# A change to a kernel

A Trainium2 kernel in raw Bass. Each change is traced through the code before it is run; then its result is given, and at the end why.

## The inputs

The reference program's inputs, by name, type and shape:

~~~text
x: float32 [128, 32, 256]
ctx_1024: float32 [128, 257, 256]
L0_xattn_Wq: float32 [256, 256]
L0_xattn_bq: float32 [256]
L0_xattn_Wk: float32 [256, 256]
L0_xattn_bk: float32 [256]
L0_xattn_Wv: float32 [256, 256]
L0_xattn_bv: float32 [256]
L0_xattn_Wo: float32 [256, 256]
L0_xattn_bo: float32 [256]
L0_attn_in_w: float32 [512, 256]
L0_attn_in_b: float32 [512]
L0_attn_conv_w: float32 [512, 1, 3]
L0_attn_conv_b: float32 [512]
L0_attn_x_proj_w: float32 [80, 512]
L0_attn_x_proj_b: float32 [80]
L0_attn_dt_w: float32 [512, 64]
L0_attn_dt_b: float32 [512]
L0_attn_A_log: float32 [512, 16]
L0_attn_D_param: float32 [512]
L0_attn_out_w: float32 [256, 512]
L0_attn_out_b: float32 [256]
L0_ffn_w_gate: float32 [1024, 256]
L0_ffn_w_up: float32 [1024, 256]
L0_ffn_w_down: float32 [256, 1024]
~~~

## The kernel

This version passes the check below. Parts that the changes do not touch are left out, as marked.

~~~python
import concourse.bass as bass
from concourse import mybir
from contextlib import ExitStack
SEQS, LEN, DIM, KEYS = 128, 32, 256, 257
INNER, STATES, RANK, HIDDEN = 512, 16, 64, 1024
P = 128
BLOCKS = 8
TOK = SEQS * LEN // BLOCKS
BSEQ = SEQS // BLOCKS
GROUPS = TOK // P
GSEQ = P // LEN
HALVES = DIM // P
TILES = INNER // P
KT = HIDDEN // P
CHUNK = 2
CPT = STATES // CHUNK
SLOTS = TILES * CPT
BG = 4
EPS = 1e-5
MAGIC = 12582912.0
SCALE = DIM ** -0.5
XROWS = RANK + STATES
PAIRED = (1, 4, 7)
A, B, C, D, E, F = range(6)
DT_BANK = (D, E, F, D)
CAP = 60.0
RING = 4
LEAD = {"scalar": 1, "gpsimd": 1, "vector": 0, "tensor": -1}
def _agenda():
    post = [(1, "y_last", 0), (2, "out_proj", 0), (3, "out_proj", 1), (3, "x2", 0), (4, "x2", 1), (4, "stats3", 0),
            (5, "norm3", 0), (7, "x_max", 0), (7, "scale_x", 0), (8, "round_x", 0), (8, "x_turn", 0),
            (9, "x_evac", 0)]
    for g in range(GROUPS):
        at = 10 + 4 * g
        post += [(at, "up", 2 * g), (at, "tanh", 2 * g), (at + 1, "gate", 2 * g),
                 (at + 1, "up", 2 * g + 1), (at + 1, "tanh", 2 * g + 1), (at + 2, "gate", 2 * g + 1),
                 (at + 2, "h_max", g), (at + 3, "scale_h", g), (at + 4, "round_h", g), (at + 4, "h_turn", g),
                 (at + 5, "h_evac", g), (at + 6, "down", g), (at + 7, "finish", g)]
    pre = [(1, "stats1", 0), (2, "norm1", 0), (4, "key_bias", 0), (4, "turn1", 0), (5, "evac1", 0),
           (5, "query", 0), (6, "q_evac", 0)]
    for g in range(GROUPS):
        at = 7 + 2 * g
        pre += [(at, "score", g), (at + 1, "s_max", g), (at + 1, "exp", g), (at + 1, "last_key", g),
                (at + 2, "p_turn", g), (at + 2, "p_sum", g), (at + 2, "p_evac", g), (at + 3, "attend", g),
                (at + 3, "z_evac", g), (at + 4, "z_turn", g), (at + 4, "zt_evac", g)]
    pre += [(18, "attn_out", 0), (18, "attn_out", 1), (18, "x1", 0), (19, "x1", 1), (19, "stats2", 0),
            (20, "norm2", 0), (22, "turn2", 0), (22, "evac2", 0)]
    for m, (a, b, c) in enumerate(((22, 23, 23), (23, 23, 24), (24, 24, 25), (24, 25, 25))):
        pre += [(a, "mix_in", m), (b, "h_evac_u", m), (c, "conv", m)]
    pre += [(24, "tanh_u", 0), (25, "silu", 0), (26, "tanh_u", 1), (26, "silu", 1), (27, "x_proj", 0),
            (27, "x_dbl", 0), (28, "dt", 0), (28, "cap", 0), (29, "softplus", 0), (29, "delta", 0),
            (29, "b_load", 0), (29, "b_load", 1), (30, "b_load", 2), (30, "dt", 1), (30, "cap", 1),
            (31, "softplus", 1), (31, "b_load", 3), (31, "delta", 1)]
    return {slot: [("post", p, g) for t, p, g in post if min(t, SLOTS - 1) == slot] +
                  [("pre", p, g) for t, p, g in sorted(pre, key=lambda e: e[0]) if t == slot]
            for slot in range(SLOTS)}
AGENDA = _agenda()
def perceiver_layer(nc, t, out):
    f32, bf16 = mybir.dt.float32, mybir.dt.bfloat16
    ALU, ACT, AX = mybir.AluOpType, mybir.ActivationFunctionType, mybir.AxisListType
    ctx = ExitStack()
    with ctx:
        def sb(name, shape, dt=f32):
            return ctx.enter_context(nc.sbuf_tensor(name, shape, dt))
        per_block = {}
        def sem(name, per):
            s = ctx.enter_context(nc.semaphore(name))
            per_block[id(s)] = (s, per)
            return s
        def reach(eng, s, block, count):
            value = block * per_block[id(s)][1] + count
            if not isinstance(value, int) or value > 0:
                eng.wait_ge(s, value)
        def after(eng, s, block, count):
            if count > 0:
                reach(eng, s, block, count)
        ident = sb("ident", [P, P])
        ident_b = sb("ident_b", [P, P], bf16)
        own_seq = sb("own_seq", [P, GSEQ])
# ... lines 80 to 101 left out
        pw = sb("pw", [P, GROUPS])
        x_in = [sb(f"x_in{i}", [P, GROUPS, DIM]) for i in range(2)]
        res = sb("res", [P, GROUPS, DIM])
        u = [sb(f"u{i}", [P, TILES, TOK]) for i in range(2)]
        delta = sb("delta", [P, TILES, TOK])
        w = sb("w", [P, TILES, TOK])
        brep = sb("brep", [P, STATES, TOK])
        y = sb("y", [P, TILES, TOK])
        decay = [sb(f"decay{i}", [P, CHUNK, BSEQ, LEN]) for i in range(2)]
        state = [sb(f"state{i}", [P, CHUNK, TOK]) for i in range(RING)]
        keys_t = [sb(f"keys_t{i}", [P, GSEQ, HALVES, KEYS]) for i in range(2)]
        keys_n = sb("keys_n", [P, GSEQ, 2, DIM])
        keys_l = sb("keys_l", [GSEQ, DIM])
        xn_t = sb("xn_t", [P, HALVES, TOK])
        q_t = sb("q_t", [P, HALVES, TOK])
        xn = sb("xn", [P, GROUPS, DIM])
        z_t = xn[:, :, :].rearrange("p g d -> p (g d)").rearrange("p (h t) -> p h t", h=HALVES)
        probs = [sb(f"probs{i}", [P, KEYS]) for i in range(2)]
        p_last = sb("p_last", [P, GSEQ])
        p_t = sb("p_t", [P, 2, P])
        pl_t = sb("pl_t", [GSEQ, P])
        z = sb("z", [P, DIM])
        h_pad = [sb(f"h_pad{i}", [P, BSEQ, LEN + 2]) for i in range(2)]
        tanh_u = q_t
        x_dbl = sb("x_dbl", [XROWS, TOK])
        junk = z
        xq_t = sb("xq_t", [P, HALVES, TOK], bf16)
        sg = sb("sg", [P, HIDDEN])
        hid = sb("hid", [P, HIDDEN])
        hq = sb("hq", [P, HIDDEN], bf16)
        xn3 = hid[:, :].rearrange("p (g d) -> p g d", g=GROUPS)
        xq = hq[:, :].rearrange("p (g d) -> p g d", g=GROUPS)
        hq_t = sb("hq_t", [P, KT, P], bf16)
        raw = [sb(f"raw{k}", [P, GROUPS, 6]) for k in range(3)]
        mv = [sb(f"mv{k}", [P, GROUPS, 2]) for k in range(3)]
        ve = [sb(f"ve{k}", [P, GROUPS]) for k in range(3)]
        rstd = [sb(f"rstd{k}", [P, GROUPS]) for k in range(3)]
# ... lines 139 to 149 left out
        hm = sb("hm", [P, GROUPS])
        ht = sb("ht", [P, GROUPS])
        hr = sb("hr", [P, GROUPS])
        sh = sb("sh", [P, GROUPS])
        beta = sb("beta", [P, GROUPS])
        wait_v = sb("wait_v", [P, 1])
        wait_p = sb("wait_p", [P, 1])
        hs = sb("hs", [P, GROUPS])
        hs127 = sb("hs127", [P, GROUPS])
        acc = ctx.enter_context(nc.psum_tensor("acc", [P, 2, TOK], f32))
        bank = ctx.enter_context(nc.psum_tensor("bank", [P, 6, TOK], f32))
        turned = bank[:, C, :].bitcast(bf16)
        stage = brep[:, :, :].rearrange("p n t -> p (n t)")
# ... lines 163 to 179 left out
        prep_p = sem("prep_p", 0)
# ... lines 181 to 191 left out
        rstd_ready = [sem(f"rstd_ready{k}", 1) for k in range(3)]
        xn_ready = [sem(f"xn_ready{k}", GROUPS) for k in range(3)]
# ... lines 194 to 204 left out
        probs_ready = sem("probs_ready", GROUPS)
        rsum_ready = sem("rsum_ready", GROUPS)
        p_last_ready = sem("p_last_ready", GROUPS)
        p_turned = sem("p_turned", GROUPS)
# ... lines 209 to 226 left out
        delta_ready = sem("delta_ready", TILES)
        w_done = sem("w_done", TILES)
        decay_ready = sem("decay_ready", SLOTS)
        input_ready = sem("input_ready", SLOTS)
        scan_done = sem("scan_done", SLOTS)
# ... lines 232 to 249 left out
        hid_ready = sem("hid_ready", 2 * GROUPS)
# ... lines 251 to 260 left out
        block = ctx.enter_context(nc.Block())
        def slots(engine, j, pre, scan, post):
            for slot in range(SLOTS):
                at = slot + LEAD[engine]
                if at < 0 and post:
                    yield "chunk", j - 2, at + SLOTS
                if 0 <= at < SLOTS and scan:
                    yield "chunk", j - 1, at
                if at >= SLOTS and pre:
                    yield "chunk", j, at - SLOTS
                for stage, part, g in AGENDA[slot]:
                    if stage == "post" and post:
                        yield part, j - 2, g
                    if stage == "pre" and pre:
                        yield part, j, g
        def phases(phase, eng):
            phase(0, 0, True, False, False)
            phase(1, 1, True, True, False)
            with eng.Fori(1, BLOCKS // 2) as i:
                phase(2 * i, 0, True, True, True)
                phase(2 * i + 1, 1, True, True, True)
            phase(BLOCKS, 0, False, True, True)
            phase(BLOCKS + 1, 1, False, False, True)
        @block.sync
        def _(sp):
            sp.dma_start(ident[:, :], t["ident"]).then_inc(w_loaded, 16)
            sp.dma_start(own_seq[:, :], t["own_seq"]).then_inc(w_loaded, 16)
            sp.dma_start(wq_s, t["Wq"]).then_inc(w_loaded, 16)
            sp.dma_start(wk_s, t["Wk"]).then_inc(w_loaded, 16)
            sp.dma_start(wv_s, t["Wv"]).then_inc(w_loaded, 16)
            sp.dma_start(o_w[:, :, :], t["WoT"]).then_inc(w_loaded, 16)
            for i, n in enumerate(("bq", "bk", "bv")):
                sp.dma_start(bias_s[:, i, :], t[n]).then_inc(w_loaded, 16)
            sp.dma_start(vo_row[:, :], t["bo"].partition_broadcast(P)).then_inc(w_loaded, 16)
            sp.dma_start(ob_row[:, :], t["out_b"].partition_broadcast(P)).then_inc(w_loaded, 16)
            sp.dma_start(in_w[:, :, :], t["in_wT"]).then_inc(w_loaded, 16)
            sp.dma_start(xp_w[:, :, :], t["x_proj_wT"]).then_inc(w_loaded, 16)
            sp.dma_start(dt_w[:, :], t["dt_wT"]).then_inc(w_loaded, 16)
            sp.dma_start(out_w[:, :, :], t["out_wT"]).then_inc(w_loaded, 16)
            sp.dma_start(cols[:, 0:7, :], t["cols"]).then_inc(w_loaded, 16)
            sp.dma_start(neg_a[:, :, :], t["A_log"]).then_inc(w_loaded, 16)
            sp.dma_start(xp_b[:, :], t["x_proj_b"]).then_inc(w_loaded, 16)
            sp.dma_start(ffn_f[0], t["w_gateT"]).then_inc(f_loaded, 16)
            sp.dma_start(ffn_f[1], t["w_upT"]).then_inc(f_loaded, 16)
            sp.dma_start(ffn_f[2], t["w_downT0"]).then_inc(f_loaded, 16)
            sp.dma_start(ffn_f[3], t["w_downT1"]).then_inc(f_loaded, 16)
            def phase(j, par, pre, scan, post):
                def load_keys_t(g):
                    reach(sp, scores_done, j, g - 1)
                    sp.dma_start(keys_t[g % 2][:, :, :, :], t["keys_t"][j * GROUPS + g])\
                        .then_inc(keys_t_loaded[g % 2], 16)
                def load_keys_n(g):
                    reach(sp, z_done, j, g)
                    sp.dma_start(keys_n[:, :, :, :], t["keys_n"][j * GROUPS + g]).then_inc(keys_n_loaded, 16)
                    sp.dma_start(keys_l[:, :], t["keys_l"][j * GROUPS + g]).then_inc(keys_n_loaded, 16)
                if pre:
                    reach(sp, x1_stored, j - 2, 16)
                    sp.dma_start(x_in[par][:, :, :], t["x"][j]).then_inc(x_loaded, 16)
                if pre:
                    load_keys_t(0)
                    load_keys_t(1)
                    load_keys_n(0)
                    load_keys_t(2)
                    load_keys_n(1)
                    load_keys_t(3)
                    load_keys_n(2)
                    load_keys_n(3)
                    reach(sp, res_biased[1], j, 1)
                    sp.dma_start(t["x1_scratch"][j], x_in[par][:, :, :]).then_inc(x1_stored, 16)
                    reach(sp, x_dbl_ready, j, 1)
                    reach(sp, b_loaded[BG - 1], j - 1, 16)
                    sp.dma_start(t["b_scratch"], x_dbl[RANK:XROWS, :]).then_inc(b_stored, 16)
                if post:
                    reach(sp, out_ready, j - 2, GROUPS)
                    sp.dma_start(out[j - 2], res[:, :, :]).then_inc(out_stored, 16)
                    reach(sp, out_stored, j - 2, 16)
                if scan:
                    reach(sp, x1_stored, j - 1, 16)
                    sp.dma_start(res[:, :, :], t["x1_scratch"][j - 1]).then_inc(res_loaded, 16)
            phases(phase, sp)
            sp.wait_ge(out_stored, 16 * BLOCKS)
            sp.wait_ge(x1_stored, 16 * BLOCKS)
            sp.wait_ge(b_stored, 16 * BLOCKS)
        @block.gpsimd
        def _(pool):
            nc.gpsimd.memset(ones, 1.0).then_inc(prep_p, 1)
            nc.gpsimd.memset(eps4[:, :], EPS).then_inc(prep_p, 1)
            nc.gpsimd.memset(magic[:, :], MAGIC).then_inc(prep_p, 1)
            nc.gpsimd.memset(pw[:, :], -0.5).then_inc(prep_p, 1)
            for i in range(2):
                nc.gpsimd.memset(h_pad[i][:, :, :], 0.0).then_inc(prep_p, 1)
                nc.gpsimd.memset(decay[i][:, :, :, :], 0.0).then_inc(prep_p, 1)
            pool.wait_ge(prep_p, 8)
            pool.wait_ge(w_ready, 1)
            def norm(k, block_, src, dst):
                reach(pool, moments_ready[k], block_, GROUPS)
                nc.gpsimd.tensor_tensor(ve[k][:, :], mv[k][:, :, 1], eps4[:, :], ALU.add).then_inc(var_ready[k], 1)
                reach(pool, var_ready[k], block_, 1)
                nc.gpsimd.tensor_tensor(rstd[k][:, :], ve[k][:, :], pw[:, :], ALU.pow).then_inc(rstd_ready[k], 1)
                reach(pool, rstd_ready[k], block_, 1)
                nc.gpsimd.tensor_tensor(wait_p[:, :], pw[:, 0:1], pw[:, 0:1], ALU.add)
                for g in range(GROUPS):
                    nc.gpsimd.tensor_scalar(dst[:, g, :], src[:, g, :], mv[k][:, g, 0:1], rstd[k][:, g:g + 1],
                                            ALU.subtract, ALU.mult).then_inc(xn_ready[k], 1)
            def add_row(k, block_, x, row):
                nc.gpsimd.tensor_tensor(x[:, :, :], x[:, :, :], row[:, :].unsqueeze(1).to_broadcast((P, GROUPS, DIM)),
                                        ALU.add).then_inc(res_biased[k], 1)
            def phase(j, par, pre, scan, post):
                for part, b, g in slots("gpsimd", j, pre, scan, post):
                    if part == "chunk":
                        m, c = divmod(g, CPT)
                        if c == 0:
                            reach(pool, w_done, b, m + 1)
                        if m == 0:
                            reach(pool, b_loaded[c * CHUNK * BG // STATES], b, 16)
                        reach(pool, summed, b, g - RING + 1)
                        nc.gpsimd.tensor_tensor(
                            state[g % RING][:, :, :],
                            w[:, m, :].unsqueeze(1).to_broadcast((P, CHUNK, TOK)),
                            brep[:, c * CHUNK:(c + 1) * CHUNK, :], ALU.mult).then_inc(input_ready, 1)
                    elif part == "norm3":
                        norm(2, b, res, xn3)
                    elif part == "norm1":
                        norm(0, b, x_in[par], xn)
                        reach(pool, xn_ready[0], b, GROUPS)
                        add_row(0, b, x_in[par], vo_row)
                    elif part == "norm2":
                        norm(1, b, x_in[par], xn)
                        reach(pool, xn_ready[1], b, GROUPS)
                        add_row(1, b, x_in[par], ob_row)
                    elif part == "last_key":
                        reach(pool, probs_ready, b, g + 1)
                        if g >= 1:
                            reach(pool, p_turned, b, g)
                        nc.gpsimd.tensor_tensor(p_last[:, :], own_seq[:, :],
                                                probs[g % 2][:, KEYS - 1:KEYS].to_broadcast((P, GSEQ)),
                                                ALU.mult).then_inc(p_last_ready, 1)
            phases(phase, pool)
        @block.scalar
        def _(act):
            act.wait_ge(w_loaded, 16 * 18)
            nc.scalar.activation(neg_a[:, :, :], neg_a[:, :, :], ACT.Exp).then_inc(prep_a, 1)
            act.wait_ge(prep_a, 1)
            nc.scalar.activation(neg_a[:, :, :], neg_a[:, :, :], ACT.Copy, scale=-1.0).then_inc(prep_a, 1)
            act.wait_ge(w_ready, 1)
            act.wait_ge(prep_p, 8)
            def phase(j, par, pre, scan, post):
                for part, b, g in slots("scalar", j, pre, scan, post):
                    if part == "chunk":
                        m, c = divmod(g, CPT)
                        if c == 0:
                            reach(act, delta_ready, b, m + 1)
                        reach(act, scan_done, b, g - 1)
                        d = delta[:, m, :].rearrange("p (q l) -> p q l", l=LEN)[:, :, 1:LEN]
                        for i in range(CHUNK):
                            n = c * CHUNK + i
                            last = nc.scalar.activation(decay[g % 2][:, i, :, 1:LEN], d, ACT.Exp,
                                                        scale=neg_a[:, m, n:n + 1])
                        last.then_inc(decay_ready, 1)
                    elif part == "scale_x":
                        reach(act, alphas_ready, b, 3)
                        for i in range(GROUPS):
                            nc.scalar.activation(xn3[:, i, :], xn3[:, i, :], ACT.Identity, bias=magic[:, 0:1],
                                                 scale=sx[:, i:i + 1]).then_inc(x_scaled, 1)
                    elif part == "x_evac":
                        reach(act, xq_turned, b, 1)
                        nc.scalar.activation(xq_t[:, :, :].rearrange("p h t -> p (h t)"), turned,
                                             ACT.Copy).then_inc(xq_t_ready, 1)
                    elif part == "tanh":
                        reach(act, gate_done, b, g + 1)
                        after(act, hid_ready, b, g - 1)
                        nc.scalar.activation(sg[:, g % 2 * TOK:(g % 2 + 1) * TOK], bank[:, A, :], ACT.Tanh,
                                             scale=ag[:, g // 2:g // 2 + 1]).then_inc(gate_tanh, 1)
                    elif part == "scale_h":
                        reach(act, hscale_ready, b, g + 1)
                        nc.scalar.activation(hid[:, :], hid[:, :], ACT.Identity, bias=magic[:, 0:1],
                                             scale=sh[:, g:g + 1]).then_inc(h_scaled, 1)
                    elif part == "h_evac":
# ... lines 439 to 453 left out
                    elif part == "exp":
# ... lines 455 to 458 left out
                        nc.scalar.activation(probs[g % 2][:, :], bank[:, D, 0:KEYS], ACT.Exp,
                                             bias=ebias[:, g:g + 1], scale=SCALE,
                                             accum_out=esum[:, g:g + 1]).then_inc(probs_ready, 1)
                    elif part == "p_evac":
                        reach(act, p_turned, b, g + 1)
# ... lines 464 to 507 left out
                    elif part == "softplus":
                        lo, hi = (0, 3) if g == 0 else (3, 4)
                        reach(act, capped, b, hi)
                        nc.scalar.activation(w[:, lo:hi, :], w[:, lo:hi, :], ACT.Exp).then_inc(exp_done, 1)
                        reach(act, exp_done, b, g + 1)
                        nc.scalar.activation(w[:, lo:hi, :], w[:, lo:hi, :], ACT.Ln, bias=1.0).then_inc(log_ready, 1)
            phases(phase, act)
        @block.vector
        def _(dve):
            link_count = [0]
            def link(ins):
                link_count[0] += 1
                ins.then_inc(prep_v, 1)
                dve.wait_ge(prep_v, link_count[0])
            dve.wait_ge(w_loaded, 16 * 18)
            dve.wait_ge(prep_p, 8)
            nc.vector.tensor_copy(ident_b[:, :], ident[:, :])
            for i in range(2):
                nc.vector.tensor_scalar(bk_rep[:, i, :], ones, bias_s[:, 1, i:i + 1], None, ALU.mult)
                nc.vector.tensor_scalar(bv_rep[:, i, :], ones, bias_s[:, 2, i:i + 1], None, ALU.mult)
            link(nc.vector.tensor_tensor(cols[:, TAP_B, :], cols[:, TAP1, :], cols[:, IN_B, :], ALU.mult))
            link(nc.vector.tensor_tensor(cols[:, TAP_B, :], cols[:, TAP_B, :], cols[:, CONV_B, :], ALU.add))
# ... lines 530 to 550 left out
            for i, q, n in parts:
                link(nc.vector.tensor_scalar(ffn_f[i], ffn_f[i], inv_s[:, n:n + 1], MAGIC, ALU.mult, ALU.add))
                link(nc.vector.tensor_scalar(ffn_f[i], ffn_f[i], MAGIC, 1.0, ALU.subtract, ALU.min))
                link(nc.vector.tensor_scalar(q, ffn_f[i], -1.0, None, ALU.max))
            nc.vector.tensor_scalar(ffn_s[:, :], ffn_s[:, :], 1.0 / 127.0, None, ALU.mult).then_inc(w_ready, 1)
            dve.wait_ge(w_ready, 1)
            dve.wait_ge(prep_a, 2)
            def phase(j, par, pre, scan, post):
                def stats(k, block_, x):
                    for i in range(GROUPS):
                        nc.vector.bn_stats(raw[k][:, i, :], x[:, i, :]).then_inc(stats_done[k], 1)
                    reach(dve, stats_done[k], block_, GROUPS)
                    nc.vector.memset(wait_v[:, :], 0.0)
                    for i in range(GROUPS):
                        nc.vector.bn_aggr(mv[k][:, i, :], raw[k][:, i, :]).then_inc(moments_ready[k], 1)
                for part, b, g in slots("vector", j, pre, scan, post):
                    if part == "chunk":
                        m, c = divmod(g, CPT)
                        reach(dve, decay_ready, b, g + 1)
                        reach(dve, input_ready, b, g + 1)
                        st = state[g % RING][:, :, :]
                        flat = st.rearrange("p c t -> p (c t)")
                        nc.vector.tensor_tensor_scan(flat, decay[g % 2][:, :, :, :].rearrange("p c q l -> p (c q l)"),
                                                     flat, 0.0, ALU.mult, ALU.add).then_inc(scan_done, 1)
                        if c in PAIRED:
                            reach(dve, scan_done, b, g + 1)
                            nc.vector.tensor_tensor(st[:, 0, :], st[:, 0, :], st[:, 1, :], ALU.add).then_inc(paired, 1)
                        if c == 1 and m:
                            done = m - 1
                            reach(dve, summed, b, (done + 1) * CPT)
                            reach(dve, mixed, b - 1, 2)
                            nc.vector.scalar_tensor_tensor(y[:, done, :], u[1 - par][:, done, :],
                                                           cols[:, D_SKIP, done:done + 1], acc[:, done % 2, :],
                                                           ALU.mult, ALU.add).then_inc(y_ready, 1)
                    elif part == "x2":
                        reach(dve, mixed, b, g + 1)
                        if g == 0:
                            reach(dve, res_loaded, b, 16)
                        r = res[:, 2 * g:2 * g + 2, :].rearrange("p g d -> p (g d)")
                        nc.vector.tensor_tensor(r, bank[:, A + g, :], r, ALU.add).then_inc(x2_ready, 1)
                    elif part == "stats3":
                        reach(dve, x2_ready, b, 2)
                        stats(2, b, res)
                    elif part == "x_max":
                        reach(dve, xn_ready[2], b, GROUPS)
                        nc.vector.tensor_reduce(amx[:, :], xn3[:, :, :], AX.X, ALU.max, apply_absolute_value=True)\
                            .then_inc(xmax_done, 1)
                        reach(dve, xmax_done, b, 1)
                        nc.vector.tensor_scalar(amx[:, :], amx[:, :], 1e-5, None, ALU.max).then_inc(xclip_done, 1)
                        reach(dve, xclip_done, b, 1)
# ... lines 601 to 605 left out
                        reach(dve, xinv_done, b, 1)
                        nc.vector.tensor_scalar(sx[:, :], iax[:, :], 127.0, None, ALU.mult).then_inc(alphas_ready, 1)
                        reach(dve, alphas_ready, b, 2)
                        nc.vector.tensor_tensor(hs[:, :], ag[:, :], au[:, :], ALU.mult).then_inc(alphas_ready, 1)
                        nc.vector.scalar_tensor_tensor(hs127[:, :], ag[:, :], 127.0, au[:, :], ALU.mult, ALU.mult)\
                            .then_inc(alphas_ready, 1)
                        reach(dve, alphas_ready, b, 5)
                    elif part == "round_x":
                        reach(dve, x_scaled, b, GROUPS)
                        nc.vector.tensor_scalar(xq[:, :, :], xn3[:, :, :], MAGIC, 127.0, ALU.subtract, ALU.min)\
                            .then_inc(xq_ready, 1)
                    elif part == "gate":
                        reach(dve, gate_tanh, b, g + 1)
                        half = slice(g % 2 * TOK, (g % 2 + 1) * TOK)
                        nc.vector.scalar_tensor_tensor(sg[:, half], sg[:, half], 1.0, bank[:, A, :],
                                                       ALU.add, ALU.mult).then_inc(gated, 1)
                        reach(dve, gated, b, g + 1)
                        reach(dve, up_done, b, g + 1)
                        after(dve, hq_ready, b, g // 2)
                        nc.vector.tensor_tensor(hid[:, half], sg[:, half], bank[:, B, :], ALU.mult)\
                            .then_inc(hid_ready, 1)
                    elif part == "h_max":
                        reach(dve, hid_ready, b, 2 * g + 2)
                        nc.vector.tensor_reduce(hm[:, g:g + 1], hid[:, :], AX.X, ALU.max, apply_absolute_value=True)\
                            .then_inc(hmax_done, 1)
                        reach(dve, hmax_done, b, g + 1)
                        nc.vector.tensor_scalar(ht[:, g:g + 1], hm[:, g:g + 1], hs[:, g:g + 1], 1e-5,
                                                ALU.mult, ALU.max).then_inc(hclip_done, 1)
                        reach(dve, hclip_done, b, g + 1)
                        nc.vector.reciprocal(hr[:, g:g + 1], ht[:, g:g + 1]).then_inc(hinv_done, 1)
# ... lines 636 to 638 left out
                        nc.vector.tensor_scalar(sh[:, g:g + 1], hr[:, g:g + 1], hs127[:, g:g + 1], None,
                                                ALU.mult).then_inc(hscale_ready, 1)
                    elif part == "round_h":
                        reach(dve, h_scaled, b, g + 1)
# ... lines 643 to 645 left out
                    elif part == "finish":
                        reach(dve, down_done, b, g + 1)
                        reach(dve, beta_ready, b, g + 1)
                        nc.vector.scalar_tensor_tensor(res[:, g, :], bank[:, C, 0:DIM], beta[:, g:g + 1],
                                                       res[:, g, :], ALU.mult, ALU.add).then_inc(out_ready, 1)
                    elif part == "y_last":
                        reach(dve, summed, b, SLOTS)
                        nc.vector.scalar_tensor_tensor(y[:, TILES - 1, :], u[par][:, TILES - 1, :],
                                                       cols[:, D_SKIP, TILES - 1:TILES], acc[:, 1, :],
                                                       ALU.mult, ALU.add).then_inc(y_ready, 1)
                    elif part == "stats1":
                        reach(dve, x_loaded, b, 16)
                        stats(0, b, x_in[par])
                    elif part == "stats2":
                        reach(dve, x1_ready, b, 2)
                        stats(1, b, x_in[par])
                    elif part == "key_bias":
                        reach(dve, xn_ready[0], b, GROUPS)
                        for i in range(GROUPS):
                            reach(dve, kb_part, b, i)
                            nc.vector.scalar_tensor_tensor(junk[:, :], xn[:, i, :], 1.0, kb_row[:, :],
                                                           ALU.mult, ALU.mult, accum_out=kb[:, i:i + 1])\
                                .then_inc(kb_part, 1)
# ... lines 669 to 672 left out
                    elif part == "s_max":
# ... lines 674 to 679 left out
                            .then_inc(nmax_done, 1)
                        reach(dve, nmax_done, b, g + 1)
                        nc.vector.scalar_tensor_tensor(ebias[:, one], kb[:, one], SCALE, nmx[:, one],
                                                       ALU.mult, ALU.add).then_inc(ebias_ready, 1)
                    elif part == "p_sum":
                        reach(dve, probs_ready, b, g + 1)
                        nc.vector.reciprocal(rsum[:, g:g + 1], esum[:, g:g + 1]).then_inc(rsum_ready, 1)
                    elif part == "x1":
                        reach(dve, attn_done, b, g + 1)
                        if g == 0:
                            reach(dve, res_biased[0], b, 1)
                        r = x_in[par][:, 2 * g:2 * g + 2, :].rearrange("p g d -> p (g d)")
                        nc.vector.tensor_tensor(r, bank[:, D + g, :], r, ALU.add).then_inc(x1_ready, 1)
                    elif part == "conv":
                        ug = u[par][:, g, :].rearrange("p (q l) -> p q l", l=LEN)
                        reach(dve, h_ready, b, g + 1)
                        for i, (tap, at) in enumerate(((TAP0, 0), (TAP2, 2))):
                            reach(dve, conv_done, b, 2 * g + i)
                            nc.vector.scalar_tensor_tensor(ug, h_pad[g % 2][:, :, at:at + LEN], cols[:, tap, g:g + 1],
                                                           ug, ALU.mult, ALU.add).then_inc(conv_done, 1)
                    elif part == "silu":
                        reach(dve, tanh_done, b, g + 1)
                        uh = u[par][:, 2 * g:2 * g + 2, :].rearrange("p m t -> p (m t)")
                        nc.vector.scalar_tensor_tensor(uh, tanh_u[:, :, :].rearrange("p m t -> p (m t)"), 1.0, uh,
                                                       ALU.add, ALU.mult).then_inc(u_ready, 1)
                    elif part == "cap":
                        lo, hi = (0, 3) if g == 0 else (3, 4)
                        for m in range(lo, hi):
                            reach(dve, dt_done, b, m + 1)
                            reach(dve, input_ready, b - 1, (m + 1) * CPT)
                            nc.vector.tensor_scalar(w[:, m, :], bank[:, DT_BANK[m], :], cols[:, DT_B, m:m + 1],
                                                    CAP, ALU.add, ALU.min).then_inc(capped, 1)
                    elif part == "delta":
                        lo, hi = (0, 3) if g == 0 else (3, 4)
                        reach(dve, log_ready, b, g + 1)
                        for m in range(lo, hi):
                            reach(dve, decay_ready, b - 1, (m + 1) * CPT)
                            nc.vector.scalar_tensor_tensor(delta[:, m, :], bank[:, DT_BANK[m], :],
                                                           cols[:, DT_B, m:m + 1], w[:, m, :],
                                                           ALU.add, ALU.max).then_inc(delta_ready, 1)
                        for m in range(lo, hi):
                            reach(dve, delta_ready, b, m + 1)
                            nc.vector.tensor_tensor(w[:, m, :], delta[:, m, :], u[par][:, m, :], ALU.mult)\
                                .then_inc(w_done, 1)
            phases(phase, dve)
        @block.tensor
        def _(pe):
            def mm(o, l, r, first=True, last=True):
                return nc.tensor.matmul(o, l, r, start=first, stop=last)
            pe.wait_ge(w_loaded, 16 * 18)
# ... lines 730 to 747 left out
            pe.wait_ge(w_ready, 1)
            def phase(j, par, pre, scan, post):
                for part, b, g in slots("tensor", j, pre, scan, post):
                    if part == "chunk":
# ... lines 752 to 830 left out
                    elif part == "p_turn":
# ... lines 832 to 834 left out
                        for k in range(2):
                            nc.tensor.transpose(bank[:, E, k * P:(k + 1) * P], probs[g % 2][:, k * P:(k + 1) * P],
                                                ident[:, :])
                        mm(bank[0:GSEQ, E, 2 * P:3 * P], p_last[:, :], ident[:, :]).then_inc(p_turned, 1)
                    elif part == "attend":
                        reach(pe, p_t_ready, b, g + 1)
# ... lines 841 to 893 left out
    def rows(m, parts):
        return m.reshape(parts, P, -1).transpose(1, 0, 2)
    def col(v):
        return v.reshape(TILES, P).T
    conv = a["L0_attn_conv_w"].reshape(INNER, 3)
    own = (np.arange(P)[:, None] // LEN == np.arange(GSEQ)[None, :]).astype(np.float32)
    down = rows(a["L0_ffn_w_down"].T, KT)
# ... lines 901 to 923 left out
def kernel(**inputs):
# ... lines 925 to 930 left out
    t = {k: nc.dram_tensor(f"in_{k}", v.shape, mybir.dt.from_np(v.dtype), kind="ExternalInput").ap()
         for k, v in laid.items()}
    t["x1_scratch"] = nc.dram_tensor("x1_scratch", (BLOCKS, P, GROUPS, DIM), f32).ap()
    t["b_scratch"] = nc.dram_tensor("b_scratch", (STATES, TOK), f32).ap()
    out = nc.dram_tensor("out", (BLOCKS, P, GROUPS, DIM), f32, kind="ExternalOutput").ap()
# ... lines 936 to 939 left out
~~~

## The check

Each version is built for the chip and then run in the instruction-level simulator with its race detector on. The run must end, and the outputs must be finite and agree with the reference within bounds. A version can fail by a data race, a semaphore race, a deadlock, NaN or inf, wrong values, a read of memory that it has not written, or a refusal by the build. The simulator fills memory that was never written with NaN and refuses most reads of bytes that still belong to an earlier tile.

## Change 1, to the kernel above

~~~diff
--- before.py
+++ after.py
@@ -20,40 +20,39 @@
 MAGIC = 12582912.0
 SCALE = DIM ** -0.5
 XROWS = RANK + STATES
-PAIRED = (1, 4, 7)
+PAIRED = (0, 2, 3, 5, 6)
 A, B, C, D, E, F = range(6)
 DT_BANK = (D, E, F, D)
 CAP = 60.0
 RING = 4
 LEAD = {"scalar": 1, "gpsimd": 1, "vector": 0, "tensor": -1}
+POST = [
+    ("y_last", [1]), ("out_proj", [2, 3]), ("x2", [3, 4]), ("stats3", [4]), ("rstd3", [5]), ("xn3", [5]),
+    ("x_max", [6]), ("scale_x", [7]), ("round_x", [8]), ("x_turn", [8]), ("x_evac", [9]),
+    ("up", [10, 12, 14, 16, 18, 20, 22, 24]), ("tanh", [11, 13, 15, 17, 19, 21, 23, 25]),
+    ("gate", [11, 13, 15, 17, 19, 21, 23, 25]), ("h_max", [13, 17, 21, 25]), ("scale_h", [14, 18, 22, 26]),
+    ("round_h", [15, 19, 23, 27]), ("h_turn", [16, 20, 24, 28]), ("h_evac", [17, 21, 25, 29]),
+    ("down", [18, 22, 26, 30]), ("finish", [19, 23, 27, 31]),
+]
+PRE = [
+    ("stats1", [1]), ("rstd1", [2]), ("xn1", [2]), ("key_bias", [3]), ("turn1", [3]), ("evac1", [4]),
+    ("query", [5]), ("q_evac", [6]), ("score", [7, 9, 11, 13]), ("s_max", [8, 10, 12, 14]),
+    ("exp", [8, 10, 12, 14]), ("p_sum", [9, 11, 13, 15]), ("p_turn", [9, 11, 13, 15]),
+    ("p_evac", [10, 12, 14, 16]), ("attend", [11, 13, 15, 17]), ("z_evac", [11, 13, 15, 17]),
+    ("z_turn", [12, 14, 16, 18]), ("zt_evac", [12, 14, 16, 18]), ("attn_out", [19, 19]), ("x1", [19, 20]),
+    ("stats2", [20]), ("rstd2", [21]), ("xn2", [21]), ("turn2", [22]), ("evac2", [22]),
+    ("mix_in", [23, 23, 24, 25]), ("h_evac_u", [23, 24, 25, 26]), ("conv", [24, 24, 25, 26]),
+    ("tanh_u", [25, 26]), ("silu", [25, 27]), ("x_proj", [27]), ("x_dbl", [27]), ("dt", [28, 30]),
+    ("cap", [28, 30]), ("softplus", [29, 31]), ("delta", [29, 31]), ("times_u", [29, 31]),
+    ("b_load", [29, 29, 30, 31]),
+]
 def _agenda():
-    post = [(1, "y_last", 0), (2, "out_proj", 0), (3, "out_proj", 1), (3, "x2", 0), (4, "x2", 1), (4, "stats3", 0),
-            (5, "norm3", 0), (7, "x_max", 0), (7, "scale_x", 0), (8, "round_x", 0), (8, "x_turn", 0),
-            (9, "x_evac", 0)]
-    for g in range(GROUPS):
-        at = 10 + 4 * g
-        post += [(at, "up", 2 * g), (at, "tanh", 2 * g), (at + 1, "gate", 2 * g),
-                 (at + 1, "up", 2 * g + 1), (at + 1, "tanh", 2 * g + 1), (at + 2, "gate", 2 * g + 1),
-                 (at + 2, "h_max", g), (at + 3, "scale_h", g), (at + 4, "round_h", g), (at + 4, "h_turn", g),
-                 (at + 5, "h_evac", g), (at + 6, "down", g), (at + 7, "finish", g)]
-    pre = [(1, "stats1", 0), (2, "norm1", 0), (4, "key_bias", 0), (4, "turn1", 0), (5, "evac1", 0),
-           (5, "query", 0), (6, "q_evac", 0)]
-    for g in range(GROUPS):
-        at = 7 + 2 * g
-        pre += [(at, "score", g), (at + 1, "s_max", g), (at + 1, "exp", g), (at + 1, "last_key", g),
-                (at + 2, "p_turn", g), (at + 2, "p_sum", g), (at + 2, "p_evac", g), (at + 3, "attend", g),
-                (at + 3, "z_evac", g), (at + 4, "z_turn", g), (at + 4, "zt_evac", g)]
-    pre += [(18, "attn_out", 0), (18, "attn_out", 1), (18, "x1", 0), (19, "x1", 1), (19, "stats2", 0),
-            (20, "norm2", 0), (22, "turn2", 0), (22, "evac2", 0)]
-    for m, (a, b, c) in enumerate(((22, 23, 23), (23, 23, 24), (24, 24, 25), (24, 25, 25))):
-        pre += [(a, "mix_in", m), (b, "h_evac_u", m), (c, "conv", m)]
-    pre += [(24, "tanh_u", 0), (25, "silu", 0), (26, "tanh_u", 1), (26, "silu", 1), (27, "x_proj", 0),
-            (27, "x_dbl", 0), (28, "dt", 0), (28, "cap", 0), (29, "softplus", 0), (29, "delta", 0),
-            (29, "b_load", 0), (29, "b_load", 1), (30, "b_load", 2), (30, "dt", 1), (30, "cap", 1),
-            (31, "softplus", 1), (31, "b_load", 3), (31, "delta", 1)]
-    return {slot: [("post", p, g) for t, p, g in post if min(t, SLOTS - 1) == slot] +
-                  [("pre", p, g) for t, p, g in sorted(pre, key=lambda e: e[0]) if t == slot]
-            for slot in range(SLOTS)}
+    found = {slot: [] for slot in range(SLOTS)}
+    for stage, parts in (("post", POST), ("pre", PRE)):
+        for slot in range(SLOTS):
+            for g in range(2 * GROUPS):
+                found[slot] += [(stage, part, g) for part, at in parts if g < len(at) and at[g] == slot]
+    return found
 AGENDA = _agenda()
 def perceiver_layer(nc, t, out):
     f32, bf16 = mybir.dt.float32, mybir.dt.bfloat16
@@ -107,7 +106,7 @@
         w = sb("w", [P, TILES, TOK])
         brep = sb("brep", [P, STATES, TOK])
         y = sb("y", [P, TILES, TOK])
-        decay = [sb(f"decay{i}", [P, CHUNK, BSEQ, LEN]) for i in range(2)]
+        decay = [sb(f"decay{i}", [P, CHUNK, BSEQ, LEN]) for i in range(3)]
         state = [sb(f"state{i}", [P, CHUNK, TOK]) for i in range(RING)]
         keys_t = [sb(f"keys_t{i}", [P, GSEQ, HALVES, KEYS]) for i in range(2)]
         keys_n = sb("keys_n", [P, GSEQ, 2, DIM])
@@ -126,7 +125,7 @@
         x_dbl = sb("x_dbl", [XROWS, TOK])
         junk = z
         xq_t = sb("xq_t", [P, HALVES, TOK], bf16)
-        sg = sb("sg", [P, HIDDEN])
+        sg = sb("sg", [P, TOK])
         hid = sb("hid", [P, HIDDEN])
         hq = sb("hq", [P, HIDDEN], bf16)
         xn3 = hid[:, :].rearrange("p (g d) -> p g d", g=GROUPS)
@@ -153,7 +152,6 @@
         sh = sb("sh", [P, GROUPS])
         beta = sb("beta", [P, GROUPS])
         wait_v = sb("wait_v", [P, 1])
-        wait_p = sb("wait_p", [P, 1])
         hs = sb("hs", [P, GROUPS])
         hs127 = sb("hs127", [P, GROUPS])
         acc = ctx.enter_context(nc.psum_tensor("acc", [P, 2, TOK], f32))
@@ -349,19 +347,15 @@
             nc.gpsimd.memset(pw[:, :], -0.5).then_inc(prep_p, 1)
             for i in range(2):
                 nc.gpsimd.memset(h_pad[i][:, :, :], 0.0).then_inc(prep_p, 1)
+            for i in range(3):
                 nc.gpsimd.memset(decay[i][:, :, :, :], 0.0).then_inc(prep_p, 1)
-            pool.wait_ge(prep_p, 8)
+            pool.wait_ge(prep_p, 9)
             pool.wait_ge(w_ready, 1)
-            def norm(k, block_, src, dst):
+            def rsqrt(k, block_):
                 reach(pool, moments_ready[k], block_, GROUPS)
                 nc.gpsimd.tensor_tensor(ve[k][:, :], mv[k][:, :, 1], eps4[:, :], ALU.add).then_inc(var_ready[k], 1)
                 reach(pool, var_ready[k], block_, 1)
                 nc.gpsimd.tensor_tensor(rstd[k][:, :], ve[k][:, :], pw[:, :], ALU.pow).then_inc(rstd_ready[k], 1)
-                reach(pool, rstd_ready[k], block_, 1)
-                nc.gpsimd.tensor_tensor(wait_p[:, :], pw[:, 0:1], pw[:, 0:1], ALU.add)
-                for g in range(GROUPS):
-                    nc.gpsimd.tensor_scalar(dst[:, g, :], src[:, g, :], mv[k][:, g, 0:1], rstd[k][:, g:g + 1],
-                                            ALU.subtract, ALU.mult).then_inc(xn_ready[k], 1)
             def add_row(k, block_, x, row):
                 nc.gpsimd.tensor_tensor(x[:, :, :], x[:, :, :], row[:, :].unsqueeze(1).to_broadcast((P, GROUPS, DIM)),
                                         ALU.add).then_inc(res_biased[k], 1)
@@ -378,23 +372,23 @@
                             state[g % RING][:, :, :],
                             w[:, m, :].unsqueeze(1).to_broadcast((P, CHUNK, TOK)),
                             brep[:, c * CHUNK:(c + 1) * CHUNK, :], ALU.mult).then_inc(input_ready, 1)
-                    elif part == "norm3":
-                        norm(2, b, res, xn3)
-                    elif part == "norm1":
-                        norm(0, b, x_in[par], xn)
+                    elif part == "rstd3":
+                        rsqrt(2, b)
+                    elif part == "rstd1":
+                        rsqrt(0, b)
+                    elif part == "rstd2":
+                        rsqrt(1, b)
+                    elif part == "evac1":
                         reach(pool, xn_ready[0], b, GROUPS)
                         add_row(0, b, x_in[par], vo_row)
-                    elif part == "norm2":
-                        norm(1, b, x_in[par], xn)
+                    elif part == "evac2":
                         reach(pool, xn_ready[1], b, GROUPS)
                         add_row(1, b, x_in[par], ob_row)
-                    elif part == "last_key":
-                        reach(pool, probs_ready, b, g + 1)
-                        if g >= 1:
-                            reach(pool, p_turned, b, g)
-                        nc.gpsimd.tensor_tensor(p_last[:, :], own_seq[:, :],
-                                                probs[g % 2][:, KEYS - 1:KEYS].to_broadcast((P, GSEQ)),
-                                                ALU.mult).then_inc(p_last_ready, 1)
+                    elif part == "times_u":
+                        for m in ((0, 1, 2) if g == 0 else (3,)):
+                            reach(pool, delta_ready, b, m + 1)
+                            nc.gpsimd.tensor_tensor(w[:, m, :], delta[:, m, :], u[par][:, m, :], ALU.mult)\
+                                .then_inc(w_done, 1)
             phases(phase, pool)
         @block.scalar
         def _(act):
@@ -403,18 +397,18 @@
             act.wait_ge(prep_a, 1)
             nc.scalar.activation(neg_a[:, :, :], neg_a[:, :, :], ACT.Copy, scale=-1.0).then_inc(prep_a, 1)
             act.wait_ge(w_ready, 1)
-            act.wait_ge(prep_p, 8)
+            act.wait_ge(prep_p, 9)
             def phase(j, par, pre, scan, post):
                 for part, b, g in slots("scalar", j, pre, scan, post):
                     if part == "chunk":
                         m, c = divmod(g, CPT)
                         if c == 0:
                             reach(act, delta_ready, b, m + 1)
-                        reach(act, scan_done, b, g - 1)
+                        reach(act, scan_done, b, g - 2 if g >= 2 else g - 1)
                         d = delta[:, m, :].rearrange("p (q l) -> p q l", l=LEN)[:, :, 1:LEN]
                         for i in range(CHUNK):
                             n = c * CHUNK + i
-                            last = nc.scalar.activation(decay[g % 2][:, i, :, 1:LEN], d, ACT.Exp,
+                            last = nc.scalar.activation(decay[g % 3][:, i, :, 1:LEN], d, ACT.Exp,
                                                         scale=neg_a[:, m, n:n + 1])
                         last.then_inc(decay_ready, 1)
                     elif part == "scale_x":
@@ -428,8 +422,8 @@
                                              ACT.Copy).then_inc(xq_t_ready, 1)
                     elif part == "tanh":
                         reach(act, gate_done, b, g + 1)
-                        after(act, hid_ready, b, g - 1)
-                        nc.scalar.activation(sg[:, g % 2 * TOK:(g % 2 + 1) * TOK], bank[:, A, :], ACT.Tanh,
+                        after(act, hid_ready, b, g)
+                        nc.scalar.activation(sg[:, :], bank[:, A, :], ACT.Tanh,
                                              scale=ag[:, g // 2:g // 2 + 1]).then_inc(gate_tanh, 1)
                     elif part == "scale_h":
                         reach(act, hscale_ready, b, g + 1)
@@ -520,7 +514,7 @@
                 ins.then_inc(prep_v, 1)
                 dve.wait_ge(prep_v, link_count[0])
             dve.wait_ge(w_loaded, 16 * 18)
-            dve.wait_ge(prep_p, 8)
+            dve.wait_ge(prep_p, 9)
             nc.vector.tensor_copy(ident_b[:, :], ident[:, :])
             for i in range(2):
                 nc.vector.tensor_scalar(bk_rep[:, i, :], ones, bias_s[:, 1, i:i + 1], None, ALU.mult)
@@ -563,6 +557,11 @@
                     nc.vector.memset(wait_v[:, :], 0.0)
                     for i in range(GROUPS):
                         nc.vector.bn_aggr(mv[k][:, i, :], raw[k][:, i, :]).then_inc(moments_ready[k], 1)
+                def normed(k, block_, x, to):
+                    reach(dve, rstd_ready[k], block_, 1)
+                    for i in range(GROUPS):
+                        nc.vector.tensor_scalar(to[:, i, :], x[:, i, :], mv[k][:, i, 0:1], rstd[k][:, i:i + 1],
+                                                ALU.subtract, ALU.mult).then_inc(xn_ready[k], 1)
                 for part, b, g in slots("vector", j, pre, scan, post):
                     if part == "chunk":
                         m, c = divmod(g, CPT)
@@ -570,7 +569,7 @@
                         reach(dve, input_ready, b, g + 1)
                         st = state[g % RING][:, :, :]
                         flat = st.rearrange("p c t -> p (c t)")
-                        nc.vector.tensor_tensor_scan(flat, decay[g % 2][:, :, :, :].rearrange("p c q l -> p (c q l)"),
+                        nc.vector.tensor_tensor_scan(flat, decay[g % 3][:, :, :, :].rearrange("p c q l -> p (c q l)"),
                                                      flat, 0.0, ALU.mult, ALU.add).then_inc(scan_done, 1)
                         if c in PAIRED:
                             reach(dve, scan_done, b, g + 1)
@@ -591,6 +590,8 @@
                     elif part == "stats3":
                         reach(dve, x2_ready, b, 2)
                         stats(2, b, res)
+                    elif part == "xn3":
+                        normed(2, b, res, xn3)
                     elif part == "x_max":
                         reach(dve, xn_ready[2], b, GROUPS)
                         nc.vector.tensor_reduce(amx[:, :], xn3[:, :, :], AX.X, ALU.max, apply_absolute_value=True)\
@@ -617,12 +618,12 @@
                     elif part == "gate":
                         reach(dve, gate_tanh, b, g + 1)
                         half = slice(g % 2 * TOK, (g % 2 + 1) * TOK)
-                        nc.vector.scalar_tensor_tensor(sg[:, half], sg[:, half], 1.0, bank[:, A, :],
+                        nc.vector.scalar_tensor_tensor(sg[:, :], sg[:, :], 1.0, bank[:, A, :],
                                                        ALU.add, ALU.mult).then_inc(gated, 1)
                         reach(dve, gated, b, g + 1)
                         reach(dve, up_done, b, g + 1)
                         after(dve, hq_ready, b, g // 2)
-                        nc.vector.tensor_tensor(hid[:, half], sg[:, half], bank[:, B, :], ALU.mult)\
+                        nc.vector.tensor_tensor(hid[:, half], sg[:, :], bank[:, B, :], ALU.mult)\
                             .then_inc(hid_ready, 1)
                     elif part == "h_max":
                         reach(dve, hid_ready, b, 2 * g + 2)
@@ -659,6 +660,10 @@
                     elif part == "stats2":
                         reach(dve, x1_ready, b, 2)
                         stats(1, b, x_in[par])
+                    elif part == "xn1":
+                        normed(0, b, x_in[par], xn)
+                    elif part == "xn2":
+                        normed(1, b, x_in[par], xn)
                     elif part == "key_bias":
                         reach(dve, xn_ready[0], b, GROUPS)
                         for i in range(GROUPS):
@@ -683,6 +688,11 @@
                                                        ALU.mult, ALU.add).then_inc(ebias_ready, 1)
                     elif part == "p_sum":
                         reach(dve, probs_ready, b, g + 1)
+                        if g >= 1:
+                            reach(dve, p_turned, b, g)
+                        nc.vector.tensor_tensor(p_last[:, :], own_seq[:, :],
+                                                probs[g % 2][:, KEYS - 1:KEYS].to_broadcast((P, GSEQ)),
+                                                ALU.mult).then_inc(p_last_ready, 1)
                         nc.vector.reciprocal(rsum[:, g:g + 1], esum[:, g:g + 1]).then_inc(rsum_ready, 1)
                     elif part == "x1":
                         reach(dve, attn_done, b, g + 1)
@@ -717,10 +727,6 @@
                             nc.vector.scalar_tensor_tensor(delta[:, m, :], bank[:, DT_BANK[m], :],
                                                            cols[:, DT_B, m:m + 1], w[:, m, :],
                                                            ALU.add, ALU.max).then_inc(delta_ready, 1)
-                        for m in range(lo, hi):
-                            reach(dve, delta_ready, b, m + 1)
-                            nc.vector.tensor_tensor(w[:, m, :], delta[:, m, :], u[par][:, m, :], ALU.mult)\
-                                .then_inc(w_done, 1)
             phases(phase, dve)
         @block.tensor
         def _(pe):
~~~

### Trace

1. Hunks in the diff's order.
 - `PAIRED` goes from (1,4,7) to (0,2,3,5,6).
 - `_agenda` is rebuilt from `POST`/`PRE`; slots change, and so does the order inside a slot.
 - `decay` gets 3 buffers; `sg` shrinks to [P, TOK]; `wait_p` is removed.
 - Pool zeroes three decay buffers and `prep_p` waits become 9. `norm` is cut to `rsqrt`. `add_row` moves to `evac1`/`evac2`. `last_key` is removed and `times_u` added.
 - Scalar: decay index `g % 3`, a new `scan_done` count, `tanh` waits `hid_ready` g.
 - Vector: `normed`, decay `g % 3`, single-width `sg`, `p_last` in `p_sum`, and the `w` product removed.

2. `prep_p`: 4 memsets, 2 of `h_pad` and 3 of decay give 9. The printed waits say 9. The tensor engine's preamble is left out, so any wait there is unknown.

3. Decay ring. Is each buffer free when scalar writes it?
 - g=0 writes decay[0], last read by chunk 30 of the block before, so it needs count 32b-1. The wait is g-1 = -1, giving 32b-1.
 - g=1 writes decay[1], last read by chunk 31, needing 32b. The wait gives 32b+0.
 - g=2 writes decay[2], last read by chunk 29; the wait gives 32b.
 - g=3 needs chunk 0 scanned, count 1, and g-2=1.
 - g=31 needs chunk 28, count 29, and g-2=29.
 The counts are exact. Column 0 keeps the zeros of the new memset loop.

4. Space: decay adds 2*16*32*4 = 4096 bytes and `sg` gives back 2048, so growth is about 2 KiB per partition. The declarations in lines 80 to 101 and 139 to 149 are left out, so no total can be formed.

5. `sg` with one half. `tanh` g waits `hid_ready` g, so `gate` g-1 has finished reading `sg`. `gate` g waits `gate_tanh` g+1, then `gated` g+1 before its second read. Width TOK matches bank A. The buffer use is ordered.

6. `times_u` on Pool reads `delta[m]`, `u[par]` and `w[m]`, all in SBUF, after `delta_ready` m+1. That count also follows the vector read of `w[m]` in `delta`. May the next block's `delta` overwrite `delta[m]` while Pool still reads it? The next `cap` waits `input_ready` (b-1, (m+1)*8), and the Pool chunks of tile m come after `reach(pool, w_done, b, m + 1)`. `delta` follows `cap` on vector, so this is ordered.
 At slot 31 Pool yields chunk (j,0) before `times_u` 1. It needs `w_done` 1, which `times_u` 0 at slot 29 gives. No cycle arises there.

7. `normed` on vector waits `rstd_ready` 1, and that follows `moments_ready` through Pool. `add_row` waits `xn_ready` GROUPS before changing `x_in`. `p_last` in `p_sum` waits `probs_ready` g+1 and, for g>=1, `p_turned` g. The operands are SBUF and legal.

8. The order inside a slot. The new loop is:
 `for g in range(2 * GROUPS): found[slot] += [(stage, part, g) for part, at in parts if g < len(at) and at[g] == slot]`.
 So g is outermost and the table order counts only among entries of equal g. Does a part with small g ever need one with larger g in the same slot on the same engine?

9. Post, slot 13. The tables give `("tanh", [11, 13, ...])`, `("gate", [11, 13, ...])` and `("h_max", [13, 17, 21, 25])`.
 - g=0: `h_max`[0]=13 matches, while `gate`[0]=11 does not. The entry `h_max` 0 is appended.
 - g=1: `tanh`[1]=13 and `gate`[1]=13 are appended afterwards.
 Vector therefore meets `h_max` 0 before `gate` 1. The first line of `h_max` is `reach(dve, hid_ready, b, 2 * g + 2)`, that is 8b+2.
 `hid_ready` rises only in `gate`, by 1 per part, with `per` = 2*GROUPS = 8. In block b only `gate` 0 (slot 11) has run, so the value is 8b+1. `gate` 1 is behind the wait in the same in-order vector stream, and no other printed engine increments `hid_ready`.
 In the kernel before the change, `gate` 2g+1 and `h_max` g shared slot at+2, with `gate` earlier in the list and no sorting of `post`. The regrouping by g turned that order round.

10. When is this reached? `phase(0, ...)` and `phase(1, ...)` have post False. The first post is in the `Fori` trip i=1, phase(2), b=0: the wait asks for 2 and the value stays 1. The same inversion stands at slot 17 (`h_max` 1 before `gate` 3), slot 21 and slot 25.

11. Pre, slot 26, for an earlier cycle. `tanh_u`[1]=26 (g=1) precedes `h_evac_u`[3]=26 (g=3). `silu` g covers tiles 2g and 2g+1, so `tanh_u` 1 should need `conv` 3, whose `reach(dve, h_ready, b, g + 1)` needs `h_evac_u` 3. If both parts run on scalar, which the names and the left-out lines 464 to 507 suggest, scalar blocks itself in phase 0 already. Their waits are not printed, so this stays a likely second cycle of the same kind.

12. Other same-slot pairs. Slot 15: `round_h` 0 (g=0) precedes `gate` 2 (g=2), which waits `hq_ready` 1; that order is right. Slot 19: `finish` 0, `round_h` 1 and `gate` 4 also come in a workable order.

13. `PAIRED` now has 5 entries. The `paired` semaphore's `per` value and the tensor chunk code are left out (lines 232 to 249 and 752 to 830). Whether they derive from `PAIRED` cannot be told. `c == 1` still triggers y, independent of the pairing.

14. Weighing. The decay ring, `sg` and `times_u` close by their own waits. The vector self-wait of step 9 holds on every schedule, as the only increment able to satisfy it sits behind it in the same stream. Step 11 would be the same kind of stop, earlier. The forecast is that the run never ends.

Verdict before the run: it deadlocks (chance of passing: 2 in 100).

### Result

The version deadlocked.

~~~text
DeadlockException: Deadlock detected!
simulate(): machine quiescent with 30 timeline(s) still parked — deadlock:
  core 0 I-1035: parked on SemWait { wait: SyncWait { sync_type: semaphore, id: 135, ant_name: Some("turned_done1"), wait_mode: sem_ge_imm, wait_value: Some(1), wait_reg: None }, receive_overhead_ns: 8 }
  core 0 I-2391: parked on SemWait { wait: SyncWait { sync_type: semaphore, id: 158, ant_name: Some("x1_ready"), wait_mode: sem_ge_imm, wait_value: Some(2), wait_reg: None }, receive_overhead_ns: 7 }
[cut]
~~~

## Trying a fix

Two parked waits are printed, then the message is cut. `x1_ready` at value 2 is the vector wait opening `stats2` in block 0. Change 1 gives `x1` slots [19, 20] and `stats2` slot [20], but its loop puts `g` outermost, so slot 20 lists `stats2` 0 before `x1` 1, the only printed source of the second increment, in the same in-order stream. The `turned_done1` wait for 1 is likely downstream. Step 8 asked about this order; step 9 found `h_max` before `gate`; `stats3` before `x2` 1 in slot 4 is another pair. The repair must follow table order in every slot. That alone would put `gate` 2 before `round_h` 0, whose `hq_ready` it likely needs, so `round_h` moves ahead of `gate`.

~~~diff
--- before.py
+++ after.py
@@ -31,6 +31,7 @@
     ("x_max", [6]), ("scale_x", [7]), ("round_x", [8]), ("x_turn", [8]), ("x_evac", [9]),
     ("up", [10, 12, 14, 16, 18, 20, 22, 24]), ("tanh", [11, 13, 15, 17, 19, 21, 23, 25]),
+    ("round_h", [15, 19, 23, 27]),
     ("gate", [11, 13, 15, 17, 19, 21, 23, 25]), ("h_max", [13, 17, 21, 25]), ("scale_h", [14, 18, 22, 26]),
-    ("round_h", [15, 19, 23, 27]), ("h_turn", [16, 20, 24, 28]), ("h_evac", [17, 21, 25, 29]),
+    ("h_turn", [16, 20, 24, 28]), ("h_evac", [17, 21, 25, 29]),
     ("down", [18, 22, 26, 30]), ("finish", [19, 23, 27, 31]),
 ]
@@ -51,6 +52,6 @@
     for stage, parts in (("post", POST), ("pre", PRE)):
         for slot in range(SLOTS):
-            for g in range(2 * GROUPS):
-                found[slot] += [(stage, part, g) for part, at in parts if g < len(at) and at[g] == slot]
+            for part, at in parts:
+                found[slot] += [(stage, part, g) for g, when in enumerate(at) if when == slot]
     return found
 AGENDA = _agenda()
~~~

Each producer now precedes its consumer in a shared slot: `x2` and `stats3`, `x1` and `stats2`, `gate` and `h_max`, `conv` and `tanh_u`, `round_h` and the next `gate`. No slot number, wait or buffer changes. Among the new risks are that `score` now precedes `p_turn`, and `exp` precedes `p_evac`, whose waits are partly left out, and that the `paired` arithmetic, not reached in the run of change 1, could still be wrong with the new `PAIRED`. A pass is more likely than not. Chance of passing: 77 in 100.

The patched version passed the check.

The run confirms that the new order lets the check end and pass; no chip ran it. The patch cures the fault and gives up no part of the change. "The repair must follow table order in every slot" is too strong: other slot numbers for the colliding parts would also do. The `round_h` move rests partly on left-out lines, and no run tested it alone.

## Why change 1 failed

Deciding rule, from the code: on one engine's in-order stream, a wait must not stand ahead of an increment without which its count cannot be reached. Before the change, `pre` was sorted by slot alone and listed `x1` 1 just ahead of `stats2` in slot 19. A chip would hang too: by the code the wait can never be met, and the Trainium skill's page on debugging hangs names unsatisfiable semaphore waits as a cause.

The trace in hindsight. The forecast of a deadlock was right, but on another instance of the fault. Step 9's inversion is first met in phase 2, which the run never reached. Step 11 looked for an earlier cycle and took slot 26, partly on left-out lines. Slot 20 of phase 0 was missed, though `x1`, `stats2` and both waits are printed; step 12's other pairs skip it too. Three statements are false or too wide, without harm. Step 6 says that `times_u` reads `w[m]`: it reads `delta[m]` and `u[par]` and writes `w[m]`, and its wait on `delta_ready` does follow the vector read of `w[m]`. Step 5 says that `tanh` g waits `hid_ready` g: at g=0 `after` issues no wait, so the reads of `sg` in the block before are kept apart by other waits, some of them in left-out lines. Step 3 calls the decay counts exact, but at g=2 the buffer needs only 32b-2 (chunk 29 scanned) while the wait asks for 32b, which is safe and stricter than needed. The patched version lacks both named inversions: its order puts `gate` before `h_max` and `h_evac_u` before `tanh_u`. Its pass also settles the doubt of step 4 on space and, for the simulator only, the doubts of steps 2 and 13 on the tensor preamble and `PAIRED`.

To carry over. When a schedule table is regrouped, list for every slot and engine the parts in emitted order, starting in the first phase, and check that every increment that a wait needs from its own engine comes earlier.
